# A change to a kernel

A Trainium2 kernel in raw Bass. Each change is traced through the code before it is run; then its result is given, and at the end why.

## The inputs

From the reference program:

~~~python
kernel_name = 'mk_early_fusion_d2_tok_img256_r4_1a2104'
~~~

The reference program's inputs, by name, type and shape:

~~~text
x: float32 [128, 1, 224, 224]
txt: float32 [128, 32, 64]
L0_tok_W: float32 [7, 64]
L0_tok_b: float32 [64]
L0_attn_ln_w: float32 [64]
L0_attn_ln_b: float32 [64]
L0_attn_Wu: float32 [64, 128]
L0_attn_bu: float32 [128]
L0_attn_Wv: float32 [64, 128]
L0_attn_bv: float32 [128]
L0_attn_Wbase: float32 [64, 128]
L0_attn_bbase: float32 [128]
L0_attn_q_w: float32 [1, 128]
L0_attn_q_b: float32 [1, 128]
L0_attn_k_w: float32 [1, 128]
L0_attn_k_b: float32 [1, 128]
L0_attn_w_rel: float32 [2047]
L0_attn_Wo: float32 [128, 64]
L0_attn_bo: float32 [64]
L0_ffn_hl_w: float32 [4, 16, 64]
L0_ffn_hl_b: float32 [4, 16]
L0_ffn_wq: float32 [4, 4, 16, 16]
L0_ffn_wk: float32 [4, 16, 16]
L0_ffn_wv: float32 [4, 16, 16]
L0_ffn_gate_w: float32 [4, 4, 64]
L0_ffn_gate_b: float32 [4, 4]
L0_ffn_ln_g: float32 [16]
L0_ffn_ln_b: float32 [16]
L0_ffn_fc1_w: float32 [16, 16]
L0_ffn_fc1_b: float32 [16]
L0_ffn_fc2_w: float32 [16, 16]
L0_ffn_fc2_b: float32 [16]
L0_ffn_fnorm_g: float32 [16]
L0_ffn_fnorm_b: float32 [16]
L0_ffn_fgate_w: float32 [4, 64]
L1_attn_Wk: float32 [64, 64]
L1_attn_Wv: float32 [64, 64]
L1_attn_Wr: float32 [64, 64]
L1_attn_Wo: float32 [64, 64]
L1_attn_Wk_ffn: float32 [64, 256]
L1_attn_Wv_ffn: float32 [256, 64]
L1_attn_Wr_ffn: float32 [64, 64]
L1_attn_g1: float32 [64]
L1_attn_b1: float32 [64]
L1_attn_g2: float32 [64]
L1_attn_b2: float32 [64]
L1_attn_spatial_decay: float32 [64]
L1_attn_spatial_first: float32 [64]
L1_ffn_Wr: float32 [64, 64]
L1_ffn_br: float32 [64]
L1_ffn_W1: float32 [64, 64, 128]
L1_ffn_b1: float32 [64, 128]
L1_ffn_W2: float32 [64, 128, 64]
L1_ffn_b2: float32 [64, 64]
~~~

## The kernel

This version passes the check below. Parts that the changes do not touch are left out, as marked.

~~~python
from contextlib import ExitStack
import numpy as np
import concourse.bass as bass
from concourse import mybir
F32 = mybir.dt.float32
BF16 = mybir.dt.bfloat16
U32 = mybir.dt.uint32
ALU = mybir.AluOpType
ACT = mybir.ActivationFunctionType
AX_X = mybir.AxisListType.X
ds = bass.ds
B, IMG, TXT, D = 128, 224, 32, 64
GRID = 8
NTOK = GRID * GRID + TXT
# ... lines 15 to 20 left out
NH, NE, DH = 4, 4, 16
NM = NH * NE
# ... lines 23 to 32 left out
def wait(eng, sem, value):
    if isinstance(value, int) and value <= 0:
        return
    eng.wait_ge(sem, value)
# ... lines 37 to 52 left out
class Link:
    def __init__(self, eng, sem, g, per, at=0):
        self.eng, self.sem, self.base, self.per, self.n = eng, sem, g * per + at, per - at, 0
    def __call__(self, ins):
        self.n += 1
        assert self.n <= self.per
        ins.then_inc(self.sem, 1)
        self.eng.wait_ge(self.sem, self.base + self.n)
def build(nc, t_in, out):
    ctx = ExitStack()
    with ctx:
        def sb(name, shape, dt=F32):
            return ctx.enter_context(nc.sbuf_tensor(name, shape, dt))
        def sem(name):
# ... lines 67 to 78 left out
        PS = ctx.enter_context(nc.psum_tensor("PS", [P, 8, 512], F32))
# ... lines 80 to 93 left out
        lo_, hi_ = slice(0, 64), slice(64, 128)
        every = slice(None)
# ... lines 96 to 139 left out
        f_wq = sb("f_wq", [P, 2, NE, P])
        f_wk = sb("f_wk", [P, 2, P])
        f_wv = sb("f_wv", [P, 2, D])
        f_gw = sb("f_gw", [P, 2, NH * NE])
# ... lines 144 to 147 left out
        for k in range(2):
            late_loads.append((f_hl[64 * k:64 * k + 64, k, :], t_in["t_hl_w"]))
            late_loads.append((f_fg[64 * k:64 * k + 64, k, :], t_in["t_fgate_w"]))
            for n in range(NH):
                rows = slice(64 * k + DH * n, 64 * k + DH * n + DH)
# ... lines 153 to 158 left out
        for n in range(NH):
            late_loads.append((f_gw[64 * (n % 2):64 * (n % 2) + 64, n // 2, NE * n:NE * n + NE],
# ... lines 161 to 168 left out
        f_gb = weight("f_gb", [1, G, NH * NE],
# ... lines 170 to 190 left out
        cmask = tabs("cmask", [NTOK, NE, NTOK // 2]).bitcast(BF16)
# ... lines 192 to 223 left out
        qF = tb("qF", [P, 2, NE, G * NTOK])
# ... lines 225 to 229 left out
        Pe = tx("Pe", [NTOK, 2, 2, NE * NTOK])
        negmax = tx("negmax", [NTOK, 2, 2, NE])
        PT = tx("PT", [NTOK, 2, NH, NE * NTOK])
        OTf = tx("OTf", [P, 2, NE * NTOK])
# ... lines 234 to 295 left out
        xb = te("xb", [P, 4, EB, D])
        wx = te("wx", [P, 4, EB, NHX + D])
        xT = te("xT", [D + 1, 2, EB * SLOT])
        hT = te("hT", [P, 2, EB * SLOT])
        yb = te("yb", [P, 2, EB, D])
        Y2g = te("Y2g", [NTOK, B * D])
        zt = sb("zt", [P, 1024])
        wpack = t_in["t_experts"]
        XD = nc.dram_tensor("routed_rows", (NBLK * SLOT, D), F32, kind="Internal").ap()
        YD = nc.dram_tensor("expert_rows", (NBLK * SLOT, D), F32, kind="Internal").ap()
        weights_in = sem("weights_in")
        late_in, zeros_set = sem("late_in"), sem("zeros_set")
        txt_in = sem("txt_in")
        img_in = [sem("img_in0"), sem("img_in1")]
        const_set, mask_set = sem("const_set"), sem("mask_set")
        rows_done, rows_kept = sem("rows_done"), sem("rows_kept")
        cols_done, cols_kept = sem("cols_done"), sem("cols_kept")
        wrep_done, gsel_done = sem("wrep_done"), sem("gsel_done")
        tok_done, tok_kept = sem("tok_done"), sem("tok_kept")
        tokT_done, tokT_kept = sem("tokT_done"), sem("tokT_kept")
        hank_done, rope_chain, rope_set = sem("hank_done"), sem("rope_chain"), sem("rope_set")
        ln_chain = sem("ln_chain")
        ln_var, ln_rstd, ln_xn = sem("ln_var"), sem("ln_rstd"), sem("ln_xn")
        ln_xT, ln_xF = sem("ln_xT"), sem("ln_xF")
        a_proj, a_silu = sem("a_proj"), sem("a_silu")
# ... lines 321 to 328 stand in the diff
        out_sem = sem("out_sem")
        (d_xr, d_lg, d_lgS, d_m8, d_i8, d_top, d_chain, d_diff, d_exp, d_oh, d_cnt, d_nblk, d_base, d_off, d_rank, d_rankS, d_slots, d_cmp, d_blkp, d_blk, zeros_out, scat, e_ones, e_xT, e_xTs, e_up, e_h, e_down, e_y, e_go, d_go, d_sum, d_comb) = map(sem, (
            "d_xr d_lg d_lgS d_m8 d_i8 d_top d_chain d_diff d_exp d_oh d_cnt d_nblk d_base d_off d_rank d_rankS d_slots d_cmp d_blkp d_blk zeros_out scat e_ones e_xT e_xTs e_up e_h e_down e_y e_go d_go d_sum d_comb").split())
        e_in = [sem(f"e_in{u}") for u in range(4)]
        e_st = [sem(f"e_st{u}") for u in range(2)]
        gath = [sem(f"gath{c}") for c in range(4)]
        block = ctx.enter_context(nc.Block())
        x_img = t_in["x"].rearrange("(g i) o (c p) w -> g p (i o c) w", i=G, c=2)
        def bank(i, parts, cols):
            return PS[0:parts, i, 0:cols]
        def hgroup(g):
            return H[:, ds(g * GC, GC)]
        def ln_sums(eng, g, u, k):
            c = ln_chain
            c0 = k * NG * 5 + g * 5
            v = hgroup(g).rearrange("p (b d) -> p b d", d=D)
            s = stat[0:NTOK, u, 0, 0:G]
            m = stat[0:NTOK, u, 1, 0:G]
            xcg, sqg = xc[0:NTOK, u, :], sq[0:NTOK, u, :]
            eng.tensor_reduce(s, v, AX_X, ALU.add).then_inc(c, 1)
            eng.wait_ge(c, c0 + 1)
            eng.tensor_scalar(m, s, -1.0 / D, None, ALU.mult).then_inc(c, 1)
            eng.wait_ge(c, c0 + 2)
            eng.tensor_tensor(xcg.rearrange("p (b d) -> p b d", d=D), v,
                              m.unsqueeze(2).broadcast_to([NTOK, G, D]), ALU.add).then_inc(c, 1)
# ... lines 354 to 396 left out
        def _(pe):
# ... lines 398 to 464 left out
            def a_scores(g, u):
                pe.wait_ge(a_rope, g + 1)
                wait(pe, a_kern, g)
                for b in range(G):
                    t = slice(b * NTOK, (b + 1) * NTOK)
                    mm = pe.matmul(PS[0:NTOK, K_, t], ka[:, u, t], qa[:, u, t], start=True, stop=True)
                mm.then_inc(a_qk_done, 1)
            def a_attend(g, u):
# ... lines 473 to 475 left out
                for b in range(G):
                    t = slice(b * NTOK, (b + 1) * NTOK)
# ... lines 478 to 504 left out
            def b_transpose(g, u):
                pe.wait_ge(ln_xn, NG + g + 1)
                wait(pe, b_vx, g)
                wait(pe, b_pad, g)
                to_features(xn[0:NTOK, u, :], F_).then_inc(ln_xT, 1)
            def b_heads(g, u):
                pe.wait_ge(ln_xF, NG + g + 1)
                pe.matmul(bank(F_, P, FC), f_hl[:, :, :].rearrange("p k d -> p (k d)"), xF[:, u, :],
                          start=True, stop=True).then_inc(b_sx, 1)
            def b_values(g, u):
                pe.wait_ge(b_sxF, g + 1)
                for q in range(2):
                    pe.matmul(PS[0:NTOK, F_, q * P:(q + 1) * P], sxF[:, u, q * NTOK:(q + 1) * NTOK],
                              f_wv[:, :, :].rearrange("p k d -> p (k d)"), start=True, stop=True)
                to_tokens(sxF[:, u, :], F_, GC).then_inc(b_vs, 1)
            def project(w, u, bk):
                for par in range(2):
                    o = PS[:, bk, 0:G * NTOK].rearrange("p (q r t) -> p q r t", q=2, r=2)[:, :, par, :]
                    mm = pe.matmul(o, w[:, par, :], sxF[:, u, :].rearrange("p (q t) -> p q t", q=2),
                                   start=True, stop=True)
                return mm
            def b_keys(g, u):
                wait(pe, b_gd, g - 2)
                project(f_wk, u, Q_).then_inc(b_k, 1)
            def b_query(e):
                def stage(g, u):
                    pe.wait_ge(b_kk, g + 1)
                    wait(pe, b_qk, g * NE + e)
                    project(f_wq[:, :, e, :], u, Q_).then_inc(b_q, 1)
                return stage
            def tokens(b):
                return slice(b * NTOK, (b + 1) * NTOK)
            def b_scores(b, p):
                def stage(g, u):
                    k = (g * G + b) * 2 + p
# ... lines 540 to 546 stand in the diff
                        for i in range(2):
                            rows = slice(32 * (2 * p + i), 32 * (2 * p + i) + DH)
                            mm = pe.matmul(PS[0:NTOK, i, e * NTOK:(e + 1) * NTOK], qF[rows, u, e, tokens(b)],
                                           kF[rows, u, tokens(b)], start=False, stop=True, skip_group_check=True)
                    mm.then_inc(b_s, 1)
                return stage
            def b_turn(b, p):
                def stage(g, u):
                    k = (g * G + b) * 2 + p
                    for i in range(2):
                        pe.wait_ge(b_exp, 2 * k + i + 1)
                        wait(pe, b_ptk, 2 * k - 1 + i)
                        for e in range(NE):
                            t = slice(e * NTOK, (e + 1) * NTOK)
                            mm = pe.transpose(PS[0:NTOK, T0_ + i, t], Pe[:, p, i, t], ident[0:NTOK, 0:NTOK])
                        mm.then_inc(b_pt, 1)
                return stage
            def b_attend(b):
                def stage(g, u):
                    pe.wait_ge(b_ptk, (g * G + b) * 4 + 4)
                    if b == 0:
                        pe.wait_ge(b_vx, g + 1)
                    wait(pe, b_o, g * G + b)
                    for n in range(NH):
                        mm = pe.matmul(PS[32 * n:32 * n + 32, O_, 0:NE * NTOK], Vx[:, u, b * NH + n, :], PT[:, b % 2, n, :],
                                       start=True, stop=True)
                    mm.then_inc(b_av, 1)
                return stage
            def b_back(b):
                def stage(g, u):
                    pe.wait_ge(b_avk, g * G + b + 1)
                    for e in range(NE):
                        mm = pe.transpose(PS[0:NTOK, O_, e * P:(e + 1) * P], OTf[:, b % 2, e * NTOK:(e + 1) * NTOK],
                                          ident[:, :])
                    mm.then_inc(b_bt, 1)
                return stage
            def b_outT(k):
                def stage(g, u):
                    pe.wait_ge(b_om, g * G + 2 * k + 2)
                    if k == 0:
                        pe.wait_ge(b_qk, (min(g + 3, NG) if isinstance(g, int) else g + 3) * NE)
                    else:
                        pe.wait_ge(b_oF, g * 2 + 1)
                    for c in range(4):
                        mm = pe.transpose(PS[:, Q_, c * NTOK:(c + 1) * NTOK],
                                          OT[:, u, 2 * k + c // 2, (c % 2) * P:(c % 2 + 1) * P], ident[0:NTOK, 0:NTOK])
                    mm.then_inc(b_oT, 1)
                return stage
            def b_gates(g, u):
                pe.wait_ge(b_oF, g * 2 + 2)
# ... lines 597 to 599 left out
                    for h in range(2):
                        mm = pe.matmul(PS[0:NTOK, Q_, b * NM:(b + 1) * NM], OF[:, b * 2 + h, :], f_gw[:, h, :],
                                       start=False, stop=True, skip_group_check=True)
                mm.then_inc(b_gate, 1)
            def b_fx(g, u):
                pe.wait_ge(b_hn, g + 1)
                wait(pe, b_wd, g)
                to_features(hn[:, :], Z_).then_inc(b_fxT, 1)
            def b_fc1s(g, u):
                pe.wait_ge(b_fxF, g + 1)
                pe.matmul(bank(Z_, P, FC), f_fc1[:, 0, :], fxF[:, :], start=True, stop=True).then_inc(b_fc1, 1)
            def b_fc2s(g, u):
                pe.wait_ge(b_h1, g + 1)
                pe.matmul(bank(Z_, P, FC), f_fc2[:, 0, :], h1[:, :], start=True, stop=True).then_inc(b_fc2, 1)
            def b_yTs(g, u):
                pe.wait_ge(b_y, g + 1)
                to_tokens(yF[:, :], Z_).then_inc(b_yT, 1)
            def b_foTs(g, u):
                pe.wait_ge(b_fo, g + 1)
                to_features(fo[:, :], Z_).then_inc(b_foT, 1)
            def b_fgates(g, u):
                pe.wait_ge(b_foF, g + 1)
                for q in range(2):
                    mm = pe.matmul(PS[0:NTOK, Z_, q * 2 * NH:(q + 1) * 2 * NH], foF[:, q * NTOK:(q + 1) * NTOK],
                                   f_fg[:, :, :].rearrange("p k n -> p (k n)"), start=True, stop=True)
                mm.then_inc(b_fg, 1)
            grouped(pe, NG,
                    (1, b_transpose), (2, b_scores(0, 0)), (3, b_turn(3, 1)), (3, b_attend(2)), (5, b_fc2s), (4, b_outT(0)),
                    (2, b_scores(0, 1)), (2, b_turn(0, 0)), (3, b_back(2)), (5, b_yTs), (4, b_outT(1)),
                    (1, b_heads), (2, b_scores(1, 0)), (2, b_turn(0, 1)), (3, b_attend(3)), (4, b_gates),
                    (2, b_scores(1, 1)), (2, b_turn(1, 0)), (3, b_back(3)),
                    (1, b_values), (2, b_scores(2, 0)), (2, b_turn(1, 1)), (2, b_attend(0)), (1, b_keys),
                    (5, b_foTs), (2, b_scores(2, 1)), (1, b_query(0)), (2, b_turn(2, 0)), (2, b_back(0)),
                    (5, b_fgates), (1, b_query(1)), (2, b_scores(3, 0)), (2, b_turn(2, 1)), (2, b_attend(1)), (1, b_query(2)),
                    (4, b_fx), (2, b_scores(3, 1)), (2, b_turn(3, 0)), (1, b_query(3)), (2, b_back(1)), (4, b_fc1s))
            pe.wait_ge(b_h, NG)
            T_, A_, R_, OO, T2, K0, K1, ZZ = range(8)
            def c_transpose(g, u):
                pe.wait_ge(ln_xn, 2 * NG + g + 1)
                wait(pe, ln_xF, 2 * NG + g)
                to_features(xn[0:NTOK, u, :], T_).then_inc(ln_xT, 1)
            def flat(w):
                return w[:, :, :].rearrange("p k d -> p (k d)")
            def c_kvr(g, u):
                pe.wait_ge(ln_xF, 2 * NG + g + 1)
                wait(pe, c_kvS, g)
                pe.matmul(PS[:, A_, 0:FC], flat(c_wk), xF[:, u, :], start=True, stop=True)
                pe.matmul(PS[:, A_, FC:2 * FC], flat(c_wv), xF[:, u, :], start=True, stop=True)
                pe.matmul(PS[:, R_, 0:FC], flat(c_wr), xF[:, u, :], start=True, stop=True).then_inc(c_kv, 1)
            def c_out(g, u):
                pe.wait_ge(c_sy, g + 1)
                wait(pe, c_x2, g)
                for q in range(2):
                    mm = pe.matmul(PS[0:NTOK, OO, q * P:(q + 1) * P], sy[:, q * NTOK:(q + 1) * NTOK], flat(c_wo),
                                   start=True, stop=True)
                mm.then_inc(c_wod, 1)
            def c_transpose2(g, u):
                pe.wait_ge(c_xn2, g + 1)
                wait(pe, c_h2F, g)
                to_features(xn2[:, u, :], T2).then_inc(c_xT2, 1)
            def c_mix(g, u):
                pe.wait_ge(c_h2F, g + 1)
# ... lines 662 to 736 left out
        def _(act):
# ... lines 738 to 749 left out
            for j in range(GRID):
                act.wait_ge(tok_done, j + 1)
                o = tokF[:, :].rearrange("p (b i j) -> p b i j", i=GRID, j=GRID)[:, :, :, j]
                act.activation(o, PS[:, 6 + j % 2, :].rearrange("p (b i) -> p b i", i=GRID), ACT.Identity,
                               bias=tokb[:, :]).then_inc(tok_kept, 1)
# ... lines 755 to 758 left out
            def a_features(g, u):
                act.wait_ge(ln_xT, g + 1)
                wait(act, a_proj, (g - 1) * 4)
                act.activation(xF[:, u, :], bank(T_, P, FC), ACT.Identity, bias=a_lnb[:, :],
                               scale=a_lnw[:, :]).then_inc(ln_xF, 1)
            def a_silus(g, u):
                wait(act, a_rope, g - 1)
                wait(act, a_uo, g - 1)
                for k, (bk, dst, bias) in enumerate(((B_, Bs, a_bb), (S_, Bw, a_bs), (U_, U, a_bu))):
                    act.wait_ge(a_proj, g * 4 + k + 1)
                    act.activation(dst[:, u, :], bank(bk, P, G * NTOK), ACT.Silu, bias=bias[:, :]).then_inc(a_silu, 1)
# ... lines 770 to 774 left out
            def copy_out(dst, src, **kw):
                return act.activation(dst, src, ACT.Identity, **kw)
            def b_features(g, u):
                act.wait_ge(ln_xT, NG + g + 1)
                copy_out(xF[:, u, :], bank(F_, P, FC)).then_inc(ln_xF, 1)
            def b_headF(g, u):
                act.wait_ge(b_sx, g + 1)
                copy_out(sxF[:, u, :], bank(F_, P, FC), bias=f_hlb[:, :]).then_inc(b_sxF, 1)
            def b_valuesV(g, u):
                act.wait_ge(b_vs, g + 1)
                act.wait_ge(b_pad, g + 1)
                wait(act, b_av, (g - 1) * G)
                copy_out(Vx[:, u, :, 0:DH], bank(F_, NTOK, GC).rearrange("p (n d) -> p n d", d=DH)).then_inc(b_vx, 1)
            def b_keysK(g, u):
                act.wait_ge(b_k, g + 1)
                wait(act, b_s, (g - 1) * 2 * G)
                act.activation(kF[:, u, :], bank(Q_, P, G * NTOK), ACT.Identity,
                               scale=float(DH) ** 0.5).then_inc(b_kk, 1)
            def b_queryQ(e):
                def stage(g, u):
                    act.wait_ge(b_q, g * NE + (e + 1))
                    wait(act, b_s, (g - 1) * 2 * G)
                    copy_out(qF[:, u, e, :], bank(Q_, P, G * NTOK)).then_inc(b_qk, 1)
                return stage
# ... lines 799 to 807 stand in the diff
                    wait(act, b_av, g * G + b - 1)
                    for i in range(2):
                        act.wait_ge(b_pt, ((g * G + b) * 2 + p) * 2 + i + 1)
                        copy_out(PT[:, b % 2, 2 * p + i, :], bank(T0_ + i, NTOK, NE * NTOK)).then_inc(b_ptk, 1)
                return stage
            def b_attendF(b):
                def stage(g, u):
                    act.wait_ge(b_av, g * G + b + 1)
                    wait(act, b_bt, g * G + b - 1)
                    copy_out(OTf[:, b % 2, :], bank(O_, P, NE * NTOK)).then_inc(b_avk, 1)
                return stage
            def b_outF(k):
                def stage(g, u):
                    wait(act, b_gate, g)
                    act.wait_ge(b_oT, g * 2 + k + 1)
                    copy_out(OF[:, 4 * k:4 * k + 4, :], bank(Q_, P, 4 * NTOK)
                             .rearrange("p (c t) -> p c t", c=4)).then_inc(b_oF, 1)
                return stage
            def b_gexp(g, u):
                act.wait_ge(b_gd, g + 1)
                act.activation(ge[:, :], gd[:, :], ACT.Exp).then_inc(b_ge, 1)
            def b_fxFs(g, u):
                act.wait_ge(b_fxT, g + 1)
                wait(act, b_y, g)
                copy_out(fxF[:, :], bank(Z_, P, FC)).then_inc(b_fxF, 1)
            def b_foFs(g, u):
                act.wait_ge(b_foT, g + 1)
                wait(act, b_fg, g)
                copy_out(foF[:, :], bank(Z_, P, FC)).then_inc(b_foF, 1)
            def b_wexp(g, u):
                act.wait_ge(b_wd, g + 1)
                act.activation(ge[:, 0:G * NH], gd[:, 0:G * NH], ACT.Exp).then_inc(b_we, 1)
            grouped(act, NG,
                    (1, b_features), (3, b_turned(3, 1)), (2, b_probs(0, 0)), (3, b_attendF(2)), (4, b_outF(0)),
                    (2, b_turned(0, 0)), (2, b_probs(0, 1)), (4, b_outF(1)),
                    (1, b_headF), (2, b_turned(0, 1)), (2, b_probs(1, 0)), (3, b_attendF(3)),
                    (2, b_turned(1, 0)), (2, b_probs(1, 1)), (4, b_gexp),
                    (1, b_valuesV), (2, b_turned(1, 1)), (2, b_probs(2, 0)), (2, b_attendF(0)), (1, b_keysK),
                    (5, b_foFs), (1, b_queryQ(0)), (2, b_turned(2, 0)), (2, b_probs(2, 1)),
                    (1, b_queryQ(1)), (2, b_turned(2, 1)), (2, b_probs(3, 0)), (2, b_attendF(1)), (1, b_queryQ(2)),
                    (5, b_wexp), (4, b_fxFs), (2, b_turned(3, 0)), (2, b_probs(3, 1)), (1, b_queryQ(3)))
            act.wait_ge(b_h, NG)
            act.wait_ge(tab_set, 3)
            T_, A_, R_, OO, T2, K0, K1, ZZ = range(8)
            def c_features(g, u):
                act.wait_ge(ln_xT, 2 * NG + g + 1)
                wait(act, c_kv, g - 1)
                act.activation(xF[:, u, :], bank(T_, P, FC), ACT.Identity, bias=c_b1[:, :], scale=c_g1[:, :]).then_inc(ln_xF, 1)
            def c_kvs(g, u):
                act.wait_ge(c_kv, g + 1)
                wait(act, c_sy, g - 1)
                copy_out(kS[:, u, :], PS[:, A_, 0:FC])
                copy_out(ukS[:, u, :], PS[:, A_, 0:FC], bias=c_u[:, :])
                copy_out(vS[:, u, :], PS[:, A_, FC:2 * FC])
                act.activation(rS[:, u, :], PS[:, R_, 0:FC], ACT.Tanh, scale=0.5).then_inc(c_kvS, 1)
            def c_exps(g, u):
                act.wait_ge(c_arg, g + 1)
                wait(act, c_sy, g)
                act.activation(ex[:, :, :], arg[:, :, :], ACT.Exp).then_inc(c_exp, 1)
            def c_features2(g, u):
                act.wait_ge(c_xT2, g + 1)
                wait(act, c_ff, g)
                act.activation(h2F[:, :], bank(T2, P, FC), ACT.Identity, bias=c_b2[:, :], scale=c_g2[:, :]).then_inc(c_h2F, 1)
            def c_relu2(g, u):
                act.wait_ge(c_ff, g + 1)
                wait(act, c_vfd, g)
                wait(act, c_h, g)
                act.activation(kr[:, :, :], PS[:, K0:K1 + 1, 0:G * NTOK], ACT.Relu).then_inc(c_krS, 1)
# ... lines 876 to 890 left out
            act.activation(TV[:, 1, :], TV[:, 1, :], ACT.Exp).then_inc(d_exp, 1)
# ... lines 892 to 901 left out
        def _(pool):
# ... lines 903 to 914 left out
            pool.affine_select(out=cmask[:, :, :], in_=cmask[:, :, :], compare_op=ALU.is_ge, fill=-1e30, base=0,
                               pattern=[[0, NE], [-1, NTOK]], channel_multiplier=1).then_inc(mask_set, 1)
# ... lines 917 to 924 left out
            def a_kparts(g, u):
                pool.wait_ge(a_silu, g * 4 + 2)
                wait(pool, a_rope, g - 1)
                for dst, src, tab in ((ka, Bs, rk[0]), (kb, Bw, rk[1])):
                    pool.tensor_tensor(dst[:, u, :].rearrange("p (b t) -> p b t", b=G),
                                       src[:, u, :].rearrange("p (b t) -> p b t", b=G),
                                       tab[:, :].unsqueeze(1).broadcast_to([P, G, NTOK]), ALU.mult).then_inc(a_kpart, 1)
# ... lines 932 to 938 left out
            def b_pads(b):
                def stage(g, u):
                    pool.wait_ge(b_o, g * G + b + 1)
                    pool.wait_ge(b_pad, g + 1)
                    o = OT[:, u, b, :].rearrange("p (n e d) -> p n e d", n=NH, e=NE)
                    m = padm[:, u, b * D:(b + 1) * D].rearrange("p (n d) -> p n d", n=NH)
                    pool.tensor_tensor(o, o, m.unsqueeze(2).broadcast_to([NTOK, NH, NE, DH]),
                                       ALU.mult).then_inc(b_om, 1)
                return stage
            def b_weigh(g, u):
                pool.wait_ge(b_gs, g + 1)
                wait(pool, b_pw1, g)
                pool.tensor_tensor(M1[:, :].rearrange("p (m d) -> p m d", d=DH),
                                   OT[:, u, :, :].rearrange("p b (m d) -> p (b m) d", d=DH),
                                   gs[:, :].unsqueeze(2).broadcast_to([NTOK, G * NM, DH]), ALU.mult).then_inc(b_m1, 1)
            def b_pow1(g, u):
                pool.wait_ge(b_pw1, g + 1)
                pool.tensor_tensor(hst[:, 3, :], hst[:, 2, :], mhalf[0:NTOK, :], ALU.pow).then_inc(b_r1, 1)
            def b_pow2(g, u):
                pool.wait_ge(b_pw2, g + 1)
                pool.tensor_tensor(hst[:, 3, :], hst[:, 2, :], mhalf[0:NTOK, :], ALU.pow).then_inc(b_r2, 1)
            grouped(pool, NG, (0, b_power), (3, b_pads(2)), (5, b_pow2), (3, b_pads(3)), (4, b_weigh), (4, b_pow1),
                    (2, b_pads(0)), (2, b_pads(1)))
            pool.wait_ge(b_h, NG)
# ... lines 963 to 997 left out
        def _(dve):
# ... lines 999 to 1027 left out
            def a_norm(g, u):
                dve.wait_ge(ln_rstd, g + 1)
                wait(dve, ln_xT, g - 1)
                dve.tensor_tensor(xn[0:NTOK, u, :].rearrange("p (b d) -> p b d", d=D),
                                  xc[0:NTOK, u, :].rearrange("p (b d) -> p b d", d=D),
                                  rstd[0:NTOK, u, 0:G].unsqueeze(2).broadcast_to([NTOK, G, D]),
                                  ALU.mult).then_inc(ln_xn, 1)
            def a_ropes(g, u):
                def v(t):
                    return t[:, u, :].rearrange("p (b t) -> p b t", b=G)
                def tab(t):
                    return t[:, :].unsqueeze(1).broadcast_to([P, G, NTOK])
# ... lines 1040 to 1052 left out
            def a_kernel(g, u):
                dve.wait_ge(a_qk_done, g + 1)
                wait(dve, a_av, g - 1)
                dve.scalar_tensor_tensor(za[0:NTOK, u, :].rearrange("p (b t) -> p b t", b=G),
                                         bank(K_, NTOK, G * NTOK).rearrange("p (b t) -> p b t", b=G), 1.0 / mpe,
                                         biasT[:, :].unsqueeze(1).broadcast_to([NTOK, G, NTOK]),
# ... lines 1059 to 1070 left out
            grouped(dve, NG, (2, a_ropes), (0, a_ln), (2, a_kernel), (0, a_norm), (2, a_gate), (2, a_residual))
            dve.wait_ge(a_h, NG)
            O_, F_, Q_, Z_ = 4, 5, 6, 7
            def b_ln(g, u):
                wait(dve, ln_rstd, NG + g - 1)
                ln_sums(dve, g, u, 1)
                dve.tensor_scalar(stat[0:NTOK, u, 2, 0:G], stat[0:NTOK, u, 0, 0:G], 1.0 / D, EPS5,
                                  ALU.mult, ALU.add).then_inc(ln_var, 1)
            def b_norm(g, u):
                dve.wait_ge(ln_rstd, NG + g + 1)
                wait(dve, ln_xT, NG + g - 1)
                dve.tensor_tensor(xn[0:NTOK, u, :].rearrange("p (b d) -> p b d", d=D),
                                  xc[0:NTOK, u, :].rearrange("p (b d) -> p b d", d=D),
                                  rstd[0:NTOK, u, 0:G].unsqueeze(2).broadcast_to([NTOK, G, D]),
                                  ALU.mult).then_inc(ln_xn, 1)
            def b_padmask(g, u):
                dve.wait_ge(b_vs, g + 1)
                wait(dve, b_om, (g - 1) * G)
                if isinstance(g, int) and g == 0:
                    dg = bass.AP(PS, PS[0:NTOK, F_, GC:GC + 1].offset,
                                 [[8 * 512, NTOK], [D + DH, NH], [1, DH]])
                    dve.tensor_copy(resid.rearrange("p (n d) -> p n d", n=NH), dg)
                dve.tensor_scalar(padm[:, u, :], PS[0:NTOK, F_, GC:2 * GC], 0.0, None,
                                  ALU.not_equal).then_inc(b_pad, 1)
            def b_maxima(b, p):
# ... lines 1096 to 1110 stand in the diff
                    o = bank(O_, NTOK, 512).rearrange("p (e n j) -> p e n j", e=NE, n=NH)
                    den = oden[:, :].rearrange("p (e n) -> p e n", e=NE)
                    dve.wait_ge(b_bt, g * G + b + 1)
                    dve.reciprocal(den, o[:, :, :, DH]).then_inc(b_den, 1)
                    dve.wait_ge(b_den, g * G + b + 1)
                    if b == 0:
                        wait(dve, b_m1, g - 1)
                    dve.tensor_tensor(OT[:, u, b, :].rearrange("p (n e d) -> p e n d", n=NH, e=NE), o[:, :, :, 0:DH],
                                      den.unsqueeze(3).broadcast_to([NTOK, NE, NH, DH]), ALU.mult).then_inc(b_o, 1)
                return stage
            def groups_of(t, n):
                return t.rearrange("p (m d) -> p m d", m=n)
            def wide(s, n, w):
                return s.unsqueeze(2).broadcast_to([NTOK, n, w])
            NS = G * NH
            def b_gate1(g, u):
                dve.wait_ge(b_gate, g + 1)
                z = groups_of(bank(Q_, NTOK, G * NM), NS)
                link = Link(dve, b_chain4, g, 12, 0)
                link(dve.tensor_reduce(gst[:, 0, :], z, AX_X, ALU.max))
                dve.tensor_tensor(groups_of(gd[:, :], NS), z, wide(gst[:, 0, :], NS, NE), ALU.subtract).then_inc(b_gd, 1)
            def b_gate2(g, u):
                dve.wait_ge(b_ge, g + 1)
                wait(dve, b_m1, g)
                link = Link(dve, b_chain4, g, 12, 1)
                link(dve.tensor_reduce(gst[:, 1, :], groups_of(ge[:, :], NS), AX_X, ALU.add))
                link(dve.reciprocal(gst[:, 2, :], gst[:, 1, :]))
                dve.tensor_tensor(groups_of(gs[:, :], NS), groups_of(ge[:, :], NS), wide(gst[:, 2, :], NS, NE),
                                  ALU.mult).then_inc(b_gs, 1)
# ... lines 1140 to 1146 left out
            def head_ln_end(dst, gain, shift, link):
                def row(w):
                    return w[:, :].unsqueeze(1).broadcast_to([NTOK, NS, DH])
# ... lines 1150 to 1152 left out
            def b_mix(g, u):
                dve.wait_ge(b_m1, g + 1)
                link = Link(dve, b_chain4, g, 12, 3)
                m = M1[:, :].rearrange("p (s e d) -> p s d e", s=NS, e=NE)
                link(dve.tensor_reduce(groups_of(hm[:, :], NS), m, AX_X, ALU.add))
                link(dve.tensor_tensor(hm[:, :].rearrange("p (b d) -> p b d", b=G), hm[:, :].rearrange("p (b d) -> p b d", b=G),
                                       resid[:, :].unsqueeze(1).broadcast_to([NTOK, G, D]), ALU.add))
                head_ln_sums(groups_of(hm[:, :], NS), link).then_inc(b_pw1, 1)
            def b_hns(g, u):
                dve.wait_ge(b_r1, g + 1)
                link = Link(dve, b_chain4, g, 12, 10)
                head_ln_end(hn[:, :], f_aff[0], f_aff[1], link).then_inc(b_hn, 1)
            def b_h1s(g, u):
                dve.wait_ge(b_fc1, g + 1)
                dve.tensor_scalar(pmF[:, :], fxF[:, :], 0.0, None, ALU.not_equal)
                link = Link(dve, b_chain5, g, 15, 0)
                link(dve.tensor_scalar(h1[:, :], bank(Z_, P, FC), f_b1[:, 0:1], 0.0, ALU.add, ALU.max))
                dve.tensor_tensor(h1[:, :], h1[:, :], pmF[:, :], ALU.mult).then_inc(b_h1, 1)
            def b_ys(g, u):
                dve.wait_ge(b_fc2, g + 1)
                link = Link(dve, b_chain5, g, 15, 1)
                link(dve.scalar_tensor_tensor(yF[:, :], bank(Z_, P, FC), f_b2[:, 0:1], pmF[:, :], ALU.add, ALU.mult))
                dve.tensor_tensor(yF[:, :], yF[:, :], fxF[:, :], ALU.add).then_inc(b_y, 1)
            def b_ln2(g, u):
                dve.wait_ge(b_yT, g + 1)
                link = Link(dve, b_chain5, g, 15, 2)
                head_ln_sums(groups_of(bank(Z_, NTOK, GC), NS), link).then_inc(b_pw2, 1)
            def b_fos(g, u):
                dve.wait_ge(b_r2, g + 1)
                link = Link(dve, b_chain5, g, 15, 7)
                head_ln_end(fo[:, :], f_aff[2], f_aff[3], link).then_inc(b_fo, 1)
            def b_w1(g, u):
                dve.wait_ge(b_fg, g + 1)
                z = groups_of(bank(Z_, NTOK, NS), G)
                link = Link(dve, b_chain5, g, 15, 9)
                link(dve.tensor_reduce(gst[:, 0, 0:G], z, AX_X, ALU.max))
                link(dve.tensor_tensor(groups_of(gd[:, 0:NS], G), z, wide(gst[:, 0, 0:G], G, NH), ALU.subtract))
                dve.sem_inc(b_wd, 1)
            def b_w2(g, u):
                dve.wait_ge(b_we, g + 1)
                link = Link(dve, b_chain5, g, 15, 11)
                link(dve.tensor_reduce(gst[:, 1, 0:G], groups_of(ge[:, 0:NS], G), AX_X, ALU.add))
                link(dve.reciprocal(gst[:, 2, 0:G], gst[:, 1, 0:G]))
                link(dve.tensor_tensor(groups_of(gst[:, 3, :], G), groups_of(ge[:, 0:NS], G),
                                       wide(gst[:, 2, 0:G], G, NH), ALU.mult))
                link(dve.tensor_tensor(groups_of(hs[:, :], NS), groups_of(fo[:, :], NS), wide(gst[:, 3, :], NS, DH), ALU.mult))
                dve.tensor_tensor(hgroup(g), hgroup(g), hs[:, :], ALU.add).then_inc(b_h, 1)
            grouped(dve, NG,
                    (2, b_maxima(0, 0)), (5, b_h1s), (0, b_ln),
                    (2, b_maxima(0, 1)), (5, b_ys), (3, b_outs(2)),
                    (2, b_maxima(1, 0)), (5, b_ln2),
                    (2, b_maxima(1, 1)), (0, b_norm), (4, b_gate1), (3, b_outs(3)),
                    (2, b_maxima(2, 0)), (4, b_gate2), (5, b_fos),
                    (2, b_maxima(2, 1)), (1, b_padmask), (4, b_mix), (2, b_outs(0)),
                    (2, b_maxima(3, 0)), (5, b_w1), (4, b_hns),
                    (2, b_maxima(3, 1)), (5, b_w2), (2, b_outs(1)))
            dve.wait_ge(b_h, NG)
            T_, A_, R_, OO, T2, K0, K1, ZZ = range(8)
            link = Link(dve, c_tab, 0, 5)
            first = c_start[:, :].rearrange("p (q t) -> p q t", q=2)[:, :, 0]
            link(dve.memset(c_start[:, :], 0.0))
            link(dve.memset(first, -1e38))
            link(dve.tensor_scalar(c_w[:, :], c_w[:, :], 1.0 / NTOK, None, ALU.mult))
            link(dve.tensor_scalar(c_u[:, :], c_u[:, :], 1.0 / NTOK, None, ALU.mult))
            dve.memset(Os[:, 0:1], -1e38).then_inc(tab_set, 1)
            dve.memset(Qs[:, 0:1], 0.0).then_inc(tab_set, 1)
            dve.memset(Ns[:, 0:1], 0.0).then_inc(tab_set, 1)
            link(dve.tensor_scalar(c_decay[:, :], c_start[:, :], c_w[:, 0:1], None, ALU.add))
            dve.wait_ge(tab_set, 3)
            def rows_of(t):
                return t.rearrange("p (b d) -> p b d", d=D)
            def c_ln(g, u):
                wait(dve, ln_rstd, 2 * NG + g - 1)
                ln_sums(dve, g, u, 2)
                s_ = stat[0:NTOK, u, 0, 0:G]
                dve.tensor_scalar(stat[0:NTOK, u, 2, 0:G], s_, 1.0 / D, EPS5, ALU.mult, ALU.add)
                dve.tensor_scalar(stat[0:NTOK, u, 2, G:2 * G], s_, (1 + EPS5) / D, EPS5 * EPS5,
                                  ALU.mult, ALU.add).then_inc(ln_var, 1)
            def c_norm(g, u):
                dve.wait_ge(ln_rstd, 2 * NG + g + 1)
                wait(dve, ln_xT, 2 * NG + g - 1)
                for dst, k, done in ((xn[0:NTOK, u, :], G, ln_xn), (X1[:, u, :], 0, c_x1)):
                    dve.tensor_tensor(rows_of(dst), rows_of(xc[0:NTOK, u, :]),
                                      rstd[0:NTOK, u, k:k + G].unsqueeze(2).broadcast_to([NTOK, G, D]),
# ... lines 1237 to 1265 left out
            def c_resid(g, u):
# ... lines 1267 to 1277 left out
                link(dve.tensor_tensor(c3, v, m_.unsqueeze(2).broadcast_to([NTOK, G, D]), ALU.add))
# ... lines 1279 to 1281 left out
            def c_norm2(g, u):
                dve.wait_ge(c_rstd2, g + 1)
                wait(dve, c_xT2, g - 1)
                dve.tensor_tensor(rows_of(xn2[:, u, :]), rows_of(hc2[:, u, :]),
                                  hst2[:, u, G:2 * G].unsqueeze(2).broadcast_to([NTOK, G, D]), ALU.mult).then_inc(c_xn2, 1)
# ... lines 1287 to 1300 left out
            def d_norm(g, u):
# ... lines 1302 to 1304 left out
                dve.tensor_tensor(rows_of(xn[0:NTOK, u, :]), rows_of(xc[0:NTOK, u, :]),
                                  rstd[0:NTOK, u, 0:G].unsqueeze(2).broadcast_to([NTOK, G, D]), ALU.mult).then_inc(ln_xn, 1)
# ... lines 1307 to 1324 left out
            iota = d_iota[:, 0:NX].unsqueeze(1).broadcast_to([NTOK, B, NX])
            link = Link(dve, d_chain, 0, D_LINKS)
            for k, oh in enumerate((OH1, OH2)):
                link(dve.tensor_tensor(seq(oh[:, :]), TI[:, k, :].unsqueeze(2).broadcast_to([NTOK, B, NX]), iota, ALU.is_equal))
# ... lines 1329 to 1343 left out
            dve.tensor_tensor(seq(OD[0:NX, :]), cnt[:, 2, :].unsqueeze(2).broadcast_to([NX, B, NX]),
                              ident[0:NX, 0:NX].unsqueeze(1).broadcast_to([NX, B, NX]), ALU.mult).then_inc(d_off, 1)
# ... lines 1346 to 1369 left out
            for c in range(B // CH):
                dve.wait_ge(gath[c], 16 * 2 * CH)
                t = slice(c * CH * D, (c + 1) * CH * D)
                gate = [TV[:, k, c * CH:(c + 1) * CH].unsqueeze(2).broadcast_to([NTOK, CH, D]) for k in range(2)]
# ... lines 1374 to 1406 left out
def kernel(**inputs):
# ... lines 1408 to 1411 left out
    turned = {"t_hl_w": ("L0_ffn_hl_w", (2, 0, 1), (D, D)), "t_fgate_w": ("L0_ffn_fgate_w", (1, 0), (D, NH)),
              "t_wq": ("L0_ffn_wq", (0, 3, 1, 2), (NH, DH, NE, DH)), "t_wk": ("L0_ffn_wk", (0, 2, 1), (NH, DH, DH)),
              "t_wv": ("L0_ffn_wv", (0, 2, 1), (NH, DH, DH)), "t_fc1_w": ("L0_ffn_fc1_w", (1, 0), (DH, DH)),
              "t_fc2_w": ("L0_ffn_fc2_w", (1, 0), (DH, DH)), "t_gate_w": ("L0_ffn_gate_w", (0, 2, 1), (NH, NE * DH, NE))}
# ... lines 1416 to 1431 left out
~~~

## The check

Each version is built for the chip and then run in the instruction-level simulator with its race detector on. The run must end, and the outputs must be finite and agree with the reference within bounds. A version can fail by a data race, a semaphore race, a deadlock, NaN or inf, wrong values, a read of memory that it has not written, or a refusal by the build. The simulator fills memory that was never written with NaN and refuses most reads of bytes that still belong to an earlier tile.

## Change 1, to the kernel above

~~~diff
--- before.py
+++ after.py
@@ -321,8 +321,8 @@
         a_rope, a_kpart, a_ropec = sem("a_rope"), sem("a_kpart"), sem("a_ropec")
         a_qk_done, a_kern, a_kernc = sem("a_qk_done"), sem("a_kern"), sem("a_kernc")
         a_av, a_uo, a_wo_done, a_h = sem("a_av"), sem("a_uo"), sem("a_wo_done"), sem("a_h")
-        (b_sx, b_sxF, b_vs, b_vx, b_pad, b_k, b_kk, b_q, b_qk, b_s, b_max, b_sub, b_exp, b_pt, b_ptk, b_av, b_avk, b_bt, b_den, b_o, b_om, b_oT, b_oF, b_gate, b_gd, b_ge, b_gs, b_m1, b_pw1, b_r1, b_hn, b_fxT, b_fxF, b_fc1, b_h1, b_fc2, b_y, b_yT, b_pw2, b_r2, b_fo, b_foT, b_foF, b_fg, b_wd, b_we, b_h, b_chain4, b_chain5) = map(sem, (
-            "b_sx b_sxF b_vs b_vx b_pad b_k b_kk b_q b_qk b_s b_max b_sub b_exp b_pt b_ptk b_av b_avk b_bt b_den b_o b_om b_oT b_oF b_gate b_gd b_ge b_gs b_m1 b_pw1 b_r1 b_hn b_fxT b_fxF b_fc1 b_h1 b_fc2 b_y b_yT b_pw2 b_r2 b_fo b_foT b_foF b_fg b_wd b_we b_h b_chain4 b_chain5").split())
+        (b_sx, b_sxF, b_vs, b_vx, b_pad, b_k, b_kk, b_q, b_qk, b_s, b_max, b_exp, b_pt, b_ptk, b_av, b_avk, b_bt, b_den, b_o, b_om, b_oT, b_oF, b_gate, b_gd, b_ge, b_gs, b_m1, b_pw1, b_r1, b_hn, b_fxT, b_fxF, b_fc1, b_h1, b_fc2, b_y, b_yT, b_pw2, b_r2, b_fo, b_foT, b_foF, b_fg, b_wd, b_we, b_h, b_chain4, b_chain5) = map(sem, (
+            "b_sx b_sxF b_vs b_vx b_pad b_k b_kk b_q b_qk b_s b_max b_exp b_pt b_ptk b_av b_avk b_bt b_den b_o b_om b_oT b_oF b_gate b_gd b_ge b_gs b_m1 b_pw1 b_r1 b_hn b_fxT b_fxF b_fc1 b_h1 b_fc2 b_y b_yT b_pw2 b_r2 b_fo b_foT b_foF b_fg b_wd b_we b_h b_chain4 b_chain5").split())
         (c_kv, c_kvS, c_chain, c_arg, c_exp, c_sy, c_wod, c_x1, c_x2, c_var2, c_rstd2, c_xn2, c_xT2, c_h2F, c_ff, c_krS, c_kkS, c_r2S, c_vfd, c_fc, c_h, tab_set) = map(sem, (
             "c_kv c_kvS c_chain c_arg c_exp c_sy c_wod c_x1 c_x2 c_var2 c_rstd2 c_xn2 c_xT2 c_h2F c_ff c_krS c_kkS c_r2S c_vfd c_fc c_h tab_set").split())
         c_tab = sem("c_tab")
@@ -540,7 +540,7 @@
                     if b == 0 and p == 0:
                         pe.wait_ge(b_qk, (g + 1) * NE)
                     for i in range(2):
-                        wait(pe, b_sub, 2 * k - 1 + i)
+                        wait(pe, b_exp, 2 * k - 1 + i)
                         pe.matmul(bank(i, NTOK, NE * NTOK), identb[:, :], cmask[:, :, :].rearrange("p e t -> p (e t)"),
                                   start=True, stop=True)
                     for e in range(NE):
@@ -799,9 +799,13 @@
             def b_probs(b, p):
                 def stage(g, u):
                     k = (g * G + b) * 2 + p
+                    wait(act, b_pt, 2 * k - 2)
                     for i in range(2):
-                        act.wait_ge(b_sub, 2 * k + i + 1)
-                        act.activation(Pe[:, p, i, :], Pe[:, p, i, :], ACT.Exp).then_inc(b_exp, 1)
+                        act.wait_ge(b_max, 2 * k + i + 1)
+                        for e in range(NE):
+                            t = slice(e * NTOK, (e + 1) * NTOK)
+                            a = act.activation(Pe[:, p, i, t], PS[0:NTOK, i, t], ACT.Exp, bias=negmax[:, p, i, e:e + 1])
+                        a.then_inc(b_exp, 1)
                 return stage
             def b_turned(b, p):
                 def stage(g, u):
@@ -1096,15 +1100,10 @@
                 def stage(g, u):
                     k = (g * G + b) * 2 + p
                     dve.wait_ge(b_s, k + 1)
-                    wait(dve, b_pt, 2 * k - 2)
+                    wait(dve, b_exp, 2 * k - 2)
                     for i in range(2):
                         dve.tensor_reduce(negmax[:, p, i, :], bank(i, NTOK, NE * NTOK)
                                           .rearrange("p (e t) -> p e t", e=NE), AX_X, ALU.max, negate=True).then_inc(b_max, 1)
-                    for i in range(2):
-                        dve.wait_ge(b_max, 2 * k + i + 1)
-                        dve.tensor_tensor(Pe[:, p, i, :].rearrange("p (e t) -> p e t", e=NE),
-                                          bank(i, NTOK, NE * NTOK).rearrange("p (e t) -> p e t", e=NE),
-                                          negmax[:, p, i, :].unsqueeze(2).broadcast_to([NTOK, NE, NTOK]), ALU.add).then_inc(b_sub, 1)
                 return stage
             def b_outs(b):
                 def stage(g, u):
~~~

### Trace

1. Hunks in order.
   - (a) Semaphore list: `b_sub` leaves both the tuple and the name string. `b_exp` stays.
   - (b) PE `b_scores`: the wait before rewriting PSUM bank i (0 or 1) moves from `b_sub` to `b_exp`, at the same value `2 * k - 1 + i`.
   - (c) ACT `b_probs`: a new `wait(act, b_pt, 2 * k - 2)`. For each i there is a wait on `b_max`, then four Exp activations from PSUM bank i into `Pe[:, p, i, t]` with bias `negmax[:, p, i, e:e + 1]`. Only the last one increments `b_exp`.
   - (d) DVE `b_maxima`: the wait on `b_pt` becomes one on `b_exp` at `2 * k - 2`. The subtraction into `Pe` and its `b_sub` increments go.

2. Hunk (a): does the name string still match the tuple? `b_sub` leaves both at the same position, between `b_max` and `b_exp`. The printed users of `b_sub` (scores, probs, maxima) are all rewritten. This closes.

3. Hunk (c), operands. ACT may read PSUM as fp32. The bias is a [96,1] SBUF operand, one value per partition. `PS[0:NTOK, i, t]` is 96 columns of one bank, with t at 0, 96, 192 and 288, inside 512. The output `Pe[:, p, i, t]` is 96 by 96, and `negmax` has shape [NTOK, 2, 2, NE], so `e:e + 1` is in range. The computation exp(score − max) equals the former subtract then exp. All legal.

4. Hunk (b), PSUM reuse. Can PE overwrite bank i while ACT or DVE still reads it? For k=1, i=0 the wait is `b_exp` ≥ 1, met by the last Exp of k=0, i=0. For i=1 it is 2, met by k=0, i=1. For k=5 the values are 9 and 10, from k=4. The DVE read of the same bank finished earlier, since ACT waited `b_max` ≥ `2 * k + i + 1` first. The three earlier Exps carry no increment, but the Trainium skill says ScalarE is strict FIFO, and the fourth follows them on that queue. DVE reducing bank 1 while ACT reads bank 0 touches different banks. No conflict is seen.

5. `negmax` and `Pe` reuse. `negmax[:, p]` is rewritten at k after its use at k−2. The wait `b_exp` ≥ 2k−2 equals the count after both Exps of k−2 (k=2 gives 2, k=5 gives 8). `Pe[:, p]` is rewritten by ACT at k after PE transposes it at k−2. `b_pt` rises by two per k, so 2k−2 covers k−2. Both close.

6. The wait in (b) now makes PE depend on ACT's place in its own list, where formerly it depended only on DVE. Question: does any ACT stage ahead of probs(k−1) wait on something that comes after scores(k)? The body of `grouped` is left out. The tags are consistent across engines: (1, …) for `b_values`, `b_valuesV` and `b_padmask`, and (2, …) for scores, maxima and probs. They read as trip offset, g = t − offset, with entries run in list order.

7. The early slots of a trip, with ACT entries before the needed probs checked against PE.
   - `b_scores(0, 1)` needs probs(0,0). Ahead of it on ACT are `b_features` (needs `b_transpose`) and `b_turned(3, 1)` (needs `b_turn(3, 1)`), both earlier on PE.
   - `b_scores(1, 0)` needs probs(0,1). Ahead are attendF(2), outF(0) and turned(0,0), fed by attend(2), outT(0) and turn(0,0), all earlier on PE.
   - `b_scores(1, 1)` needs probs(1,0). Ahead are outF(1), headF and turned(0,1), fed by outT(1), heads and turn(0,1), all earlier.
   - `b_scores(2, 0)` needs probs(1,1). Ahead are attendF(3) and turned(1,0), fed by attend(3) and turn(1,0), both earlier.

   No cycle in these slots.

8. `b_scores(2, 1)`, k = 5 for g = 0, waits `b_exp` ≥ 9, which is probs(2,0), k = 4, i = 0. On ACT the list reads `(1, b_valuesV), (2, b_turned(1, 1)), (2, b_probs(2, 0))`. At trip t = 2, with scores on group 0, `b_valuesV` runs on group 1 and executes `act.wait_ge(b_pad, g + 1)`, that is `b_pad` ≥ 2.

9. Who raises `b_pad` to 2? The printed incrementer is `b_padmask`, once per group. On DVE the list reads `(2, b_maxima(2, 1)), (1, b_padmask)`, so at trip 2 padmask of group 1 stands behind maxima(2,1) of group 0. That maxima begins with `dve.wait_ge(b_s, k + 1)`, `b_s` ≥ 6, which only `b_scores(2, 1)` of group 0 gives.

10. The ring, with values:
    - PE in scores(2,1), g=0, waits `b_exp` ≥ 9 while it stands at 8 (k = 0..3 done).
    - ACT in valuesV, g=1, waits `b_pad` ≥ 2 while it stands at 1.
    - DVE in maxima(2,1), g=0, waits `b_s` ≥ 6 while it stands at 5.
    
    Each engine's stream is in program order, so none can pass its wait. Padmask of group 0 ran at trip 1, where stage 2 had not started, so that trip passes.

11. Did the ring exist before the change? PE then waited `b_sub` ≥ 9, raised by DVE in maxima(2,0), ahead of maxima(2,1) and padmask on DVE. That subtraction waited `b_pt` ≥ 6, from turn(1,0), already past on PE. So PE issued scores(2,1) without ACT, DVE went on to padmask, and valuesV was released. The change removes this route, and no list entry is moved.

12. Can another path release the ring? `b_pad` has no other printed incrementer. The other DVE waits up to maxima(2,1), such as gate2 and fos, belong to later stages that have no group at trip 2. The ring needs at least two groups: B = 128, and `b_scores(3, …)` implies G of at least 4 with `[:, :, G * NTOK]` fitting a 512-column bank, so G is 4 and NG is well above 2.

13. Later slots, briefly. `b_scores(3, 0)` needs probs(2,1), behind keysK, foFs and queryQ(0). Keys, foTs and query(0) precede it on PE. The failure at step 10 is met first in any case.

14. Weighing: data ordering on banks, `negmax` and `Pe` is sound, and the arithmetic matches. The ring at trip 2 does not depend on timing, only on the printed list orders and the offset reading of `grouped`. The forecast is a hang, with PE, ACT and DVE waiting on `b_exp`, `b_pad` and `b_s`.

Verdict before the run: it deadlocks (chance of passing: 4 in 100).

### Result

The version deadlocked.

~~~text
DeadlockException: Deadlock detected!
simulate(): machine quiescent with 43 timeline(s) still parked — deadlock:
  core 0 I-10702: parked on SemWait { wait: SyncWait { sync_type: semaphore, id: 148, ant_name: Some("b_s"), wait_mode: sem_ge_imm, wait_value: Some(6), wait_reg: None }, receive_overhead_ns: 11 }
  core 0 I-1742: parked on SemWait { wait: SyncWait { sync_type: semaphore, id: 150, ant_name: Some("b_exp"), wait_mode: sem_ge_imm, wait_value: Some(9), wait_reg: None }, receive_overhead_ns: 29 }
  core 0 I-257: parked on SemWait { wait: SyncWait { sync_type: semaphore, id: 232, ant_name: Some("scat"), wait_mode: sem_ge_imm, wait_value: Some(4096), wait_reg: None }, receive_overhead_ns: 0 }
  core 0 I-5988: parked on SemWait { wait: SyncWait { sync_type: semaphore, id: 143, ant_name: Some("b_pad"), wait_mode: sem_ge_imm, wait_value: Some(2), wait_reg: None }, receive_overhead_ns: 8 }
[cut]
~~~

## Trying a fix

Step 10 found this ring. In the cut message, `b_exp` 9 is PE in `b_scores(2, 1)`, `b_pad` 2 is ACT in `b_valuesV`, and `b_s` 6 is DVE in `b_maxima(2, 1)`. A repair must raise `b_pad` without that maxima; swapping two DVE entries keeps the direct Exp from PSUM.

~~~diff
--- before.py
+++ after.py
@@ -1203,5 +1203,5 @@
                     (2, b_maxima(1, 1)), (0, b_norm), (4, b_gate1), (3, b_outs(3)),
                     (2, b_maxima(2, 0)), (4, b_gate2), (5, b_fos),
-                    (2, b_maxima(2, 1)), (1, b_padmask), (4, b_mix), (2, b_outs(0)),
+                    (1, b_padmask), (2, b_maxima(2, 1)), (4, b_mix), (2, b_outs(0)),
                     (2, b_maxima(3, 0)), (5, b_w1), (4, b_hns),
                     (2, b_maxima(3, 1)), (5, b_w2), (2, b_outs(1)))
~~~

`b_padmask` needs `b_vs`, raised before `b_scores(2, 0)` on PE, and `b_om` from `b_pads(3)`, fed by `b_outs(3)` earlier on DVE. ACT can then run `b_valuesV` and `b_probs(2, 0)`, so `b_exp` reaches 9. The later slots, walked by wait count, show no second ring. The data hazards keep their waits, since `padm` and bank `F_` are guarded by semaphores. The remaining risk lies in left-out code and the unrun data ordering of the new Exp path; it looks small. Chance of passing: 90 in 100.

The patched version passed the check.

The run confirms that the ring is gone, and it bears out the walk of the later slots; the patched version was not run on a chip. The patch cures the fault and keeps the Exp straight from PSUM. It gives up one freedom: `b_maxima(2, 1)` now stands behind the waits of `b_padmask`. The forecast's "must raise `b_pad` without that maxima" is too strict: by the printed waits, moving `(1, b_valuesV)` behind `(2, b_probs(2, 0))` on ACT would also cut this ring, with `b_pad` still raised behind that maxima. Both forecast and trace guess at `grouped`, left out.

## Why change 1 failed

A wait must not stand ahead, in its own stream, of the work that leads to its increment. The rule comes from the code and the message. Before the change `b_sub` protected these lines: DVE raised it ahead of the entry on which it now parks. A chip would hang too: the Trainium skill's page on debugging hangs lists unsatisfiable semaphore waits as a cause.

The trace in hindsight. The forecast was right, and steps 8 to 10 decide it. Step 6's "formerly it depended only on DVE" holds for the direct wait alone: at k = 5, `b_sub` ≥ 9 needed `b_pt` ≥ 6, and the turn of k = 2 waits for `b_exp` up to 6, so ACT's Exps of k = 2 stood behind it. Step 11's "without ACT" is loose likewise; PE needed no further ACT work beyond that already passed, `b_exp` at 8 in `b_turn(1, 1)`. Step 12 misquotes `[:, :, G * NTOK]`; the code has `0:G * NTOK`, which with NTOK = 96 leaves G at 4 or 5, and of these only 4 divides B = 128. Step 12 is also false in saying that the other DVE waits up to maxima(2,1) have no group at trip 2: on its own reading `(0, b_ln)` and `(0, b_norm)` run there on group 2, but neither blocks, since the message shows the wait on `b_s` at 6 reached. Steps 6 to 10 guessed `grouped`, left out; the printed values support that reading. The patched version passed with the change's operands and data waits untouched, which bears out the conclusions of steps 3 to 5.

To carry over. When a wait is moved to a semaphore that another engine raises, list what stands ahead of that increment in that engine's interleaved stage list, and follow each wait there back for a ring.
